# A change to a kernel

A Trainium2 kernel in raw Bass. Each change is traced through the code before it is run; then its result is given, and at the end why.

## The inputs

The reference program's inputs, by name, type and shape:

~~~text
x: float32 [6250, 256]
src: int32 [100000]
dst: int32 [100000]
L0_gnn_Wl1: float32 [256, 256]
L0_gnn_Wr1: float32 [256, 256]
L0_gnn_att1: float32 [4, 64]
L0_gnn_b1: float32 [256]
L0_gnn_Wl2: float32 [256, 256]
L0_gnn_Wr2: float32 [256, 256]
L0_gnn_att2: float32 [4, 64]
L0_gnn_b2: float32 [256]
L1_gnn_W: float32 [8, 256, 32]
L1_gnn_a: float32 [8, 64]
~~~

## The kernel

This version passes the check below. Parts that the changes do not touch are left out, as marked.

~~~python
from contextlib import ExitStack
import concourse.bass as bass
from concourse import mybir
P = 128
GI = 16
Q = 4
K4 = GI // Q
ATT0 = K4 - 1
D = 256
ROW = D + 8
WIN = 9 * GI - 1
BIG = 1e30
SLOPE = 0.2
EPS = 1e-5
ALU = mybir.AluOpType
ACT = mybir.ActivationFunctionType
AX = mybir.AxisListType
F32 = mybir.dt.float32
BF16 = mybir.dt.bfloat16
I32 = mybir.dt.int32
DVE = mybir.EngineType.DVE
PE = mybir.EngineType.PE
def sizes(n_nodes, n_edges):
    tiles = -(-n_nodes // P)
    chunks = n_edges // P + 1
    while (chunks + tiles - 1) % (2 * GI):
        chunks += 1
    return tiles, chunks, chunks + tiles - 1
def cut(n):
    blocks = next(b for b in range(1, n + 1) if n % b == 0 and n // b <= P)
    return blocks, n // blocks
def gnn_program(nc, x, src, dst, wl1, wr1, att1, b1, wl2, wr2, att2, b2, w_gat, a_gat, out):
    N = out.shape[0]
    CHUNKS = dst.shape[0]
    TILES = x.shape[0] // P
    ITEMS = CHUNKS + TILES - 1
    NG = ITEMS // GI
    NB, BS = cut(ITEMS)
    CB, CS = cut(CHUNKS)
    assert NG % 2 == 0 and NG >= 4 and N % P and TILES >= 4
    FB = 4
    LAST = N - (TILES - 1) * P
    tab = [nc.dram_tensor(f"table{l}", (TILES * P, ROW), F32, kind="Internal").ap() for l in range(3)]
    hx_dram = nc.dram_tensor("hx_dram", (TILES * P, D), F32, kind="Internal").ap()
    idx_dram = nc.dram_tensor("idx_dram", (NG, P, GI), I32, kind="Internal").ap()
    rel_dram = nc.dram_tensor("rel_dram", (ITEMS, P), BF16, kind="Internal").ap()
    key_dram = nc.dram_tensor("key_dram", (ITEMS * P + 2,), F32, kind="Internal").ap()
    flag_dram = nc.dram_tensor("flag_dram", (ITEMS, 4 * P), F32, kind="Internal").ap()
    with ExitStack() as ctx:
        def sb(name, shape, dt=F32):
            return ctx.enter_context(nc.sbuf_tensor(name, shape, dt))
        def psum(name, shape):
            return ctx.enter_context(nc.psum_tensor(name, shape, F32))
        def sem(name):
            return ctx.enter_context(nc.semaphore(name))
        x3 = sb("x3", [P, TILES, 3, D], BF16)
# ... lines 57 to 60 left out
        G = sb("gathered", [P, 2, GI, ROW])
# ... lines 62 to 64 left out
        ident = sb("ident", [P, P])
# ... lines 66 to 72 left out
        DT = sb("DT", [P, 2, GI * P], BF16)
# ... lines 74 to 78 left out
        reluT = sb("reluT", [P, 5, D])
# ... lines 80 to 98 left out
        g_at = [0]
        def in_g(*shape):
            words = 1
            for n in shape:
                words *= n
            a = G[:].rearrange("p b i r -> p (b i r)")[:, g_at[0]:g_at[0] + words]
            g_at[0] += words
            return a if len(shape) == 1 else a.rearrange("p (a c) -> p a c", a=shape[0])
        W = sb("W", [P, 2, 544])
        attb = sb("attb", [P, 2, D])
        bias = sb("bias", [P, D])
        ident_b = in_g(P // 2).bitcast(BF16)
        minus_b = in_g(P // 2).bitcast(BF16)
        hbuf = in_g(4, D)
        hT = in_g(2, D)
        zsum = in_g(2, 8)
        own = in_g(4, ROW)
        res = in_g(8, D)
        xr, r1, zs, ex = (res[:, 2 * n:2 * n + 2, :] for n in range(4))
        tmp = in_g(8, D)
        nd = in_g(6, 4 * TILES)
        att_pos = nd.rearrange("p s n -> p (s n)")[:, 0:D]
        small = in_g(32, 8).rearrange("p (s b) k -> p s b k", s=4)
        assert g_at[0] <= 2 * GI * ROW
        xls = sb("xls", [P, 2, ROW])
        pool_pad = sb("pool_pad", [P, 8])
        pZ = psum("pZ", [P, 2, 512])
        pS = psum("pS", [P, 4, 512])
        pL = psum("pL", [P, 512])
        pM = psum("pM", [P, 512])
        pX, pR = pS[:, 0:2], pS[:, 2:4]
        at = [0]
        def carve(words):
            a = acc_mem[:, at[0]:at[0] + words]
            at[0] += words
            assert at[0] <= acc_mem.shape[1]
            return a
# ... lines 136 to 145 left out
        KI = max(ITEMS, P)
# ... lines 147 to 167 left out
        w_in = sem("w_in")
# ... lines 169 to 178 left out
        xls_ready = sem("xls_ready")
        xr_ready = sem("xr_ready")
# ... lines 181 to 185 left out
        s3_step = sem("s3_step")
        p0_ready = sem("p0_ready")
        p1_ready = sem("p1_ready")
        sub1_done = sem("sub1_done")
        sub2_done = sem("sub2_done")
        self_z = sem("self_z")
        self_relu = sem("self_relu")
        self_scored = sem("self_scored")
        sum_ready = sem("sum_ready")
        merge_in = sem("merge_in")
        merge_exp = sem("merge_exp")
        node_step = sem("node_step")
        bias_step = sem("bias_step")
        stat_step = sem("stat_step")
# ... lines 200 to 202 left out
        o_ready = sem("o_ready")
# ... lines 204 to 209 left out
        acc_read = sem("acc_read")
# ... lines 211 to 221 left out
        att_ready = sem("att_ready")
# ... lines 223 to 247 left out
        def heads(l):
            return 8 if l == 2 else 4
        def landed_need(l, gh):
            return (gh + (l * (NG // 2) + 1)) * 16
        def tally():
            seen = []
            def of(signal):
                return next((c for c in seen if c[0] is signal), None)
            def up(signal, n=1):
                c = of(signal)
                if c is None:
                    c = [signal, 0]
                    seen.append(c)
                c[1] += n
                return c[1]
            def settle(eng, *signals):
                for signal in signals or [c[0] for c in seen]:
                    c = of(signal)
                    if c and c[1]:
                        eng.sem_inc(signal, -c[1])
                        c[1] = 0
            def state():
                return [c[1] for c in seen if c[1]]
# ... lines 271 to 284 left out
        def weighed(i, b, second, late):
            if i < GI // 2:
                return (b, i + GI // 2) if late else None
            return (1 - b, i - GI // 2) if second else None
        def take(eng, *counts):
            for signal, n in counts:
                if n:
                    eng.sem_inc(signal, -n)
        HALF = [(TILES + 1) // 2, TILES // 2]
        QUARTER = [(TILES + 3 - b) // 4 for b in range(4)]
        EIGHTH = [(TILES + 7 - b) // 8 for b in range(8)]
        def tiles(eng, *parts, ring=2, apart=0):
            deepest = max(lag for _, lag in parts)
            def step(j, bit):
                for f, lag in parts:
                    b = (bit - lag) % ring
                    h = j + (bit - lag - b) // ring
                    t = h * ring + b
                    if not static(j) or 0 <= t < TILES:
                        f(t, b, h)
            lead = max(1 + (deepest + ring - 1) // ring, apart // ring)
            for t in range(ring * lead):
                step(t // ring, t % ring)
            with eng.Fori(lead, TILES // ring) as j:
                for bit in range(ring):
                    step(j, bit)
            for t in range(TILES // ring * ring, TILES + deepest):
                step(t // ring, t % ring)
        def pair(t):
            return 1 if static(t) and t == TILES - 1 else 2
        def by_two(b, h):
            return b % 2, h * 4 + b // 2
        def by_four(b, h):
            return b % 4, h * 2 + b // 4
        def static(v):
            return isinstance(v, int)
        def per_h(ap, H):
            return ap[:, 0:GI * H].rearrange("p (h i) -> p i h", h=H)
        def by_turn(ap, H):
            return ap.rearrange("p (a h k) -> p a h k", a=Q, h=8)[:, :, 0:H, :]
        def heads_first(row):
            return row.rearrange("o (a h k) -> o h k a", a=Q, h=8)[:, 0:4]
        def in_turns(ap):
            return ap.rearrange("o h (k a) -> o h k a", a=Q)
        def relu_slot(i):
            return reluT[:, 4 if i % (2 * Q) == Q else i % Q, :]
        def part(t, n):
            return x3[:, bass.ds(t, 1), n, :].rearrange("p o c -> p (o c)")
        def att_column(q):
            return attpad[:, q, ATT0:ATT0 + 4 * K4].rearrange("p (h k) -> p h k", k=K4)[:, :, 0]
        def turned_block(k):
            return (pL, pM)[k // FB][:, k % FB * BS:(k % FB + 1) * BS]
        def z_slot(i):
            return pZ[:, i % 2, 0:D]
        @block.sync
        def _(sp):
# ... lines 341 to 364 left out
            def attention_blocks(l):
                att = (att1, att2)[l]
                with nc.allow_non_contiguous_dma(reason="256 attention weights as columns"):
                    for h in range(4):
                        r, q = h % 2, h // 2
                        sp.dma_start(attpad[r * 64:(r + 1) * 64, q, ATT0 + K4 * h:ATT0 + 1 + K4 * h],
                                     att[h:h + 1, :].rearrange("o c -> c o")).then_inc(att_in, 16)
            def rows(t):
                return bass.ds(t * P, P)
            def node_loads(l, *more):
# ... lines 375 to 390 left out
                def store(t, b, h):
                    T = t + l * TILES
                    if l == 3:
                        sp.wait_ge(h_ready, t + (2 * TILES + 1))
                        if static(t) and t == TILES - 1:
                            sp.dma_start(out[t * P:N, :], hbuf[0:LAST, b % 4, :]).then_inc(out_stored[b % 4], 16)
                        else:
                            sp.dma_start(out[rows(t), :], hbuf[:, b % 4, :]).then_inc(out_stored[b % 4], 16)
                        return
                    sp.wait_ge(xls_ready, T + 1)
                    sp.dma_start(tab[l][rows(t), :], xls[:, b % 2, :]).then_inc(stored[b % 2], 16)
                def keep(t, b, h):
                    sp.wait_ge(h_ready, t + (TILES + 1))
                    sp.dma_start(hx_dram[rows(t), :], hbuf[:, b % 4, :]).then_inc(hx_stored[b % 4], 16)
# ... lines 405 to 413 left out
            def group_loads(l):
                H = heads(l)
# ... lines 416 to 486 left out
        def _(pool):
# ... lines 488 to 496 left out
            for b in range(NB):
                for to, frm in ((g_dst, dst), (g_src, src)):
                    nc.gpsimd.indirect_dma_start(
                        out=to[:, b, :], out_offset=None, in_=frm,
                        in_offset=bass.IndirectOffsetOnAxis(ap=ki[0:BS, 0, b:b + 1], axis=0)).then_inc(pre_gather, 16)
            def carry_wait(word=0):
                nc.gpsimd.tensor_tensor(pool_pad[:, word:word + 1], zeros[:, 0:1], zeros[:, 0:1], ALU.add)
            def node_pool(l):
                def clear(t, b, h):
                    if not (static(t) and t == 0 and l == 1):
                        pool.wait_ge(acc_zero, t + (l - 1) * TILES)
                    pool.wait_ge(acc_read, t + ((l - 1) * TILES + 1))
                    carry_wait(1)
                    if l == 2:
                        nc.gpsimd.tensor_copy(s3[:, bass.ds(t, 1), :, :].rearrange("p o s c -> p (o s c)"),
                                              zeros[:, 0:1].to_broadcast([P, 3 * WIN])).then_inc(s3_zero, 1)
                    nc.gpsimd.tensor_copy(acc[:, bass.ds(t, 1), :].rearrange("p o r -> p (o r)"),
                                          zeros[:, 0:1].to_broadcast([P, ROW])).then_inc(acc_zero, 1)
                def rest(t, b, h):
                    if not (static(t) and t == 0):
                        pool.wait_ge(split_done, t)
                    pool.wait_ge(xr_ready, t + 1)
                    carry_wait(2)
                    nc.gpsimd.tensor_tensor(r1[:, b, :], xr[:, b, :], part(t, 0), ALU.subtract).then_inc(rest_done, 1)
                def low(t, b, h):
                    pool.wait_ge(middle_done, t + 1)
                    carry_wait(3)
                    nc.gpsimd.tensor_tensor(part(t, 2), r1[:, b, :], part(t, 1), ALU.subtract).then_inc(split_done, 1)
                def later_rest(t, b, h):
                    if not static(t) or t >= OWN:
                        rest(t, b, h)
                def later_low(t, b, h):
                    if not static(t) or t >= OWN:
                        low(t, b, h)
                def residual(t, b, h):
                    pool.wait_ge(res_in[b], (h + (l - 2) * EIGHTH[b] + 1) * 16)
                    pool.wait_ge(acc_read, t + ((l - 1) * TILES + 1))
                    nc.gpsimd.tensor_tensor(tmp[:, b, :], tmp[:, b, :], res[:, b, :], ALU.add).then_inc(sum_ready, 1)
                if l == 2:
                    pool.wait_ge(edge_done, 2)
                if l == 0:
                    tiles(pool, (later_low, 2), (later_rest, 1), apart=8)
                elif l == 1:
                    tiles(pool, (clear, 0))
                elif l == 2:
                    tiles(pool, (residual, 0), (clear, 0), ring=8)
                else:
                    tiles(pool, (residual, 0), ring=8)
                    return
                pool.wait_ge(mm_done, (l + 1) * TILES)
                if l == 0:
                    pool.wait_ge(split_done, TILES)
                if l < 2:
                    pool.wait_ge(self_ready, (l + 1) * TILES)
                if l > 0:
                    pool.wait_ge(h_ready, l * TILES)
                if l == 2:
                    for b in range(4):
                        pool.wait_ge(hx_stored[b], 16 * QUARTER[b])
                for b in range(2):
                    pool.wait_ge(stored[b], 16 * HALF[b] * (l + 1))
            def gathers(l):
                nc.gpsimd.sem_inc(slots_free, (2 * GI, 2 * GI - 7, 1)[l])
                def body(gh, b):
                    pool.wait_ge(idx_in[b], 16)
                    take(pool, (idx_in[b], 16))
                    for i in range(GI):
                        if l < 2 or i % 4 == 0:
                            pool.wait_ge(slots_free, 1)
                            take(pool, (slots_free, 1))
                        nc.gpsimd.indirect_dma_start(
                            out=G[:, b, i, :], out_offset=None, in_=tab[l],
                            in_offset=bass.IndirectOffsetOnAxis(ap=idx[:, b, i:i + 1], axis=0)).then_inc(landed[b][i], 16)
                pool.addr_align(256, max_nops=0)
                with pool.Fori(0, NG // 2) as j:
# ... lines 572 to 578 left out
        def _(act):
# ... lines 580 to 599 left out
            def node_act(l):
                def exponent(t, b, h):
                    act.wait_ge(o_ready, t + 1)
                    if not (static(t) and t < 2):
                        act.wait_ge(h_ready, t - 1)
                    nc.scalar.activation(ex[:, b, :], tmp[:, b, :], ACT.Exp).then_inc(elu_exp, 1)
                def normal(t, b, h):
                    act.wait_ge(var_ready, t + ((l - 2) * TILES + 1))
                    b4, h4 = by_four(b, h)
                    if not (static(t) and t < 4):
                        if l == 2:
                            act.wait_ge(h_turned, t + (l * TILES - 3))
                            act.wait_ge(hx_stored[b4], h4 * 16)
                        else:
                            act.wait_ge(out_stored[b4], h4 * 16)
                    nc.scalar.activation(hbuf[:, b4, :], tmp[:, b, :], ACT.Identity, scale=small[:, 3, b, 0:1],
                                         bias=small[:, 3, b, 1:2]).then_inc(h_ready, 1)
                def root(t, b, h):
                    if b % 2:
                        return
                    n = pair(t)
                    act.wait_ge(mean_ready, n)
                    take(act, (mean_ready, n))
                    nc.scalar.activation(small[:, 3, b:b + n, 2], small[:, 1, b:b + n, 1], ACT.Sqrt, bias=eps_col[:]).then_inc(std_ready, 1)
                def turned(t, b, h):
                    b, h = by_two(b, h) if l == 2 else (b, h)
                    act.wait_ge(h_turned, t + (l * TILES + 1))
                    if not (l == 0 and static(t) and t < 2):
                        act.wait_ge(mm_done, t + (l * TILES - 1))
                    nc.scalar.activation(hT[:, b, :], pZ[:, b, 0:D], ACT.Copy).then_inc(ht_ready, 1)
                def products(t, b, h):
                    T = t + l * TILES
# ... lines 632 to 644 left out
                    width = ROW if l == 2 else D + 4
                    nc.scalar.activation(xls[:, b, 0:width], pX[:, b, 0:width], ACT.Copy).then_inc(xls_ready, 1)
                    if l == 0:
                        nc.scalar.activation(xr[:, b, :], pR[:, b, 0:D], ACT.Copy)
                        nc.scalar.activation(part(t, 0), pR[:, b, 0:D], ACT.Copy).then_inc(xr_ready, 1)
                def middle(t, b, h):
                    act.wait_ge(rest_done, t + 1)
                    nc.scalar.activation(part(t, 1), r1[:, b, :], ACT.Copy).then_inc(middle_done, 1)
                def part0(t, b, h):
                    act.wait_ge(mm_done, t + (TILES + 1))
                    nc.scalar.activation(part(t, 0), pR[:, b, 0:D], ACT.Copy).then_inc(p0_ready, 1)
                def part1(t, b, h):
                    act.wait_ge(sub1_done, t + 1)
                    nc.scalar.activation(part(t, 1), pR[:, b, 0:D], ACT.Copy).then_inc(p1_ready, 1)
                def part2(t, b, h):
                    act.wait_ge(sub2_done, t + 1)
                    nc.scalar.activation(part(t, 2), pR[:, b, 0:D], ACT.Copy).then_inc(xr_ready, 1)
                def self_rise(t, b, h):
                    act.wait_ge(self_z, t + 1)
                    if not (static(t) and t < 2):
                        act.wait_ge(self_scored, t - 1)
                    nc.scalar.activation(reluT[:, b, :], pL[:, 0:D], ACT.Relu).then_inc(self_relu, 1)
                def merge(t, b, h):
                    late = EARLY - 1 if l == 1 else EARLY - 2
                    if static(t) and t in (0, late):
                        part = slice(0, 4 * EARLY) if t == 0 else slice(4 * EARLY, 4 * TILES)
                        act.wait_ge(merge_in, 2 * l - (1 if t == 0 else 0))
                        for k in range(2):
                            ins = nc.scalar.activation(nd[:, 3 + k, part], nd[:, 3 + k, part], ACT.Exp)
                        ins.then_inc(merge_exp, 1)
                if l == 0:
                    tiles(act, (turned, 0), (products, 1), (middle, 2), (indices, 0), apart=APART)
                elif l == 1:
                    tiles(act, (merge, 0), (part0, 3), (turned, 2), (products, 3), (part1, 3), (self_rise, 4), (exponent, 0), (part2, 3))
                elif l == 2:
                    tiles(act, (merge, 0), (normal, 6), (root, 4), (products, 7), (turned, 6), ring=8)
                else:
                    tiles(act, (normal, 6), (root, 4), ring=8)
            def edge_act(l):
                H = heads(l)
                def linear(r):
                    if l == 2:
                        nc.scalar.activation(per_h(lin, 8), G[:, r, :, D:ROW], ACT.Copy).then_inc(lin_ready, 1)
                    else:
                        nc.scalar.activation(by_turn(lin[:], 8), G[:, r, :, D:ROW].rearrange("p (k a) h -> p a h k", a=Q), ACT.Copy).then_inc(lin_ready, 1)
                up, settle, state = tally()
                def body(gh, b, first, second, late):
                    c = 1 - b
                    for i in range(GI):
# ... lines 694 to 699 left out
                        if second and i == 0:
                            act.wait_ge(logits_done, up(logits_done))
                            nc.scalar.activation(cT[:], pL[:, 0:P], ACT.Copy).then_inc(logits_ready, 1)
                            nc.scalar.activation(first_row[:, 0:1], DT[:, c, 0:1], ACT.Copy).then_inc(logits_copied, 1)
                        if second and i == 6:
                            act.wait_ge(dif_turned, up(dif_turned))
                            if l == 2:
                                nc.scalar.activation(G[:, c, :, D:ROW], per_h(pM[:, P:2 * P], H), ACT.Exp).then_inc(ex_ready, 1)
                            else:
                                nc.scalar.activation(G[:, c, :, D:D + H].rearrange("p (k a) h -> p a h k", a=Q), by_turn(pM[:, P:2 * P], H),
# ... lines 710 to 743 left out
        def _(pe):
# ... lines 745 to 752 left out
            def row_turn(bank, colf):
                for b in range(NB):
                    mm = nc.tensor.transpose(bank[0:1, b // FB, (b % FB) * BS:(b % FB + 1) * BS], colf(b), ident[0:BS, 0:BS])
                return mm
            def block_turn(tile):
                for k in range(NB):
                    mm = nc.tensor.transpose(turned_block(k), tile[:, k, :], ident[0:BS, 0:BS])
                return mm
            row_turn(pX, lambda b: kf[0:BS, b:b + 1]).then_inc(pre_pe, 1)
            pe.wait_ge(pre_act, 1)
            def indices(t, b, h):
                if static(t) and t == REL_TURNED:
                    pe.wait_ge(pre_v, PV_REL)
                    block_turn(rel).then_inc(pre_pe, 1)
                if static(t) and t == SRC_TURNED:
                    pe.wait_ge(pre_act, 2)
                    block_turn(srcf).then_inc(pre_pe, 1)
                if static(t) and t == LAST_TURNED:
                    pe.wait_ge(pre_v, PV_FLAG)
                    pe.wait_ge(pre_act, 3)
                    block_turn(lastf).then_inc(pre_pe, 1)
            def node_pe(l):
# ... lines 775 to 780 left out
                def turn_h(t, b, h):
                    T = t + l * TILES
                    if l == 0:
                        pe.wait_ge(h_in[b], (h + 1) * 16)
                    else:
                        pe.wait_ge(h_ready, t + ((l - 1) * TILES + 1))
                    if not (l == 0 and static(t) and t < 2):
                        pe.wait_ge(ht_ready, T - 1)
                    two = b % 2
                    for q in range(2):
                        mm = nc.tensor.transpose(pZ[:, two, q * P:(q + 1) * P], hbuf[:, b, q * P:(q + 1) * P], ident[:])
                    mm.then_inc(h_turned, 1)
                def products(t, b, h):
                    T = t + l * TILES
                    b = b % 2
                    pe.wait_ge(ht_ready, T + 1)
                    if not (l == 0 and static(t) and t < 2):
                        pe.wait_ge(xls_ready, T - 1)
                    if l < 2 and not (l == 0 and static(t) and t < 2):
                        pe.wait_ge(xr_ready, T - 1)
                    width = 272 if l == 2 else D + 4
                    for q in range(2):
                        mm = nc.tensor.matmul(pX[:, b, 0:width], hT[:, b, q * P:(q + 1) * P], W[:, q, 0:width],
                                              start=(q == 0), stop=(q == 1))
                    if l < 2:
                        for q in range(2):
                            mm = nc.tensor.matmul(pR[:, b, 0:D], hT[:, b, q * P:(q + 1) * P], W[:, q, D + 4:2 * D + 4],
                                                  start=(q == 0), stop=(q == 1))
                    mm.then_inc(mm_done, 1)
                def rest1(t, b, h):
                    pe.wait_ge(p0_ready, t + 1)
                    nc.tensor.matmul(pR[:, b, 0:D], minus_b, part(t, 0), start=False, stop=True,
                                     skip_group_check=True).then_inc(sub1_done, 1)
                def rest2(t, b, h):
                    pe.wait_ge(p1_ready, t + 1)
                    nc.tensor.matmul(pR[:, b, 0:D], minus_b, part(t, 1), start=False, stop=True,
                                     skip_group_check=True).then_inc(sub2_done, 1)
                def self_sum(t, b, h):
                    pe.wait_ge(xr_ready, t + (TILES + 1))
                    pe.wait_ge(xls_ready, t + (TILES + 1))
                    if not (static(t) and t == 0):
                        pe.wait_ge(self_relu, t)
                    for q in range(2):
                        half = slice(q * P, (q + 1) * P)
                        for n in range(3):
                            nc.tensor.matmul(pL[:, half], x3[:, bass.ds(t, 1), n, half].rearrange("p o c -> p (o c)"), ident_b,
                                             start=(n == 0), stop=False)
                        mm = nc.tensor.matmul(pL[:, half], xls[:, b, half], ident[:], is_transpose=True, start=False, stop=True)
                    mm.then_inc(self_z, 1)
                def self_score(t, b, h):
                    pe.wait_ge(self_relu, t + 1)
                    if static(t) and t == 0:
                        pe.wait_ge(att_ready, 2)
                    pe.wait_ge(self_ready, t + TILES)
                    for q in range(2):
                        mm = nc.tensor.matmul(pM[:, 0:4], reluT[:, b, q * P:(q + 1) * P], att_column(q), start=(q == 0), stop=(q == 1))
                    mm.then_inc(self_scored, 1)
                if l == 0:
                    tiles(pe, (turn_h, 0), (products, 1), (indices, 0), apart=APART)
                elif l == 1:
                    tiles(pe, (self_sum, 4), (rest1, 3), (products, 2), (rest2, 3), (self_score, 4), (turn_h, 1))
                else:
                    tiles(pe, (products, 1), (turn_h, 0), ring=4)
            def edge_pe(l):
                H = heads(l)
                if l != 1:
                    pe.wait_ge(split_done, TILES + l // 2)
                if l < 2:
                    pe.wait_ge(xr_ready, (l + 1) * TILES)
                    pe.wait_ge(self_ready, (l + 1) * TILES)
                    pe.wait_ge(att_ready, l + 1)
                up, settle, state = tally()
                settled = {3: wg_done, 4: added, 5: relu_done, 7: scan_done, 9: carry_ready, 10: dif_ready, 11: dt_ready, 12: fx_ready, 13: lin_ready,
# ... lines 854 to 859 left out
                    def load_tiles():
                        tk.extend(nc.values_load_multi_w_load_instructions(
                            t_row[0:1, bass.ds(k0 + len(tk), 4)], engines=(PE,), min_val=0, max_val=TILES - 1,
                            skip_runtime_bounds_check_because="t_k is a tile number by construction")[1])
# ... lines 864 to 889 left out
                    def scores(k, more):
                        pe.wait_ge(relu_done, up(relu_done, more))
                        for q in range(2):
                            for a in range(Q):
                                nc.tensor.matmul(pL[a * (P // Q):(a + 1) * (P // Q), 0:P], attpad[:, q, ATT0 - k:ATT0 - k + P // Q],
                                                 relu_slot(Q * k + a)[:, q * P:(q + 1) * P], start=(k == 0 and q == 0), stop=False)
# ... lines 896 to 951 left out
        def _(dve):
            v = nc.vector
            n_pre = [0]
            def pre(ins, mark=None):
                n_pre[0] += 1
                ins.then_inc(pre_v, 1)
                dve.wait_ge(pre_v, n_pre[0])
                assert mark is None or mark == n_pre[0], (mark, n_pre[0])
# ... lines 960 to 1024 left out
            def clear_sums():
                dve.wait_ge(pre_flag, 16)
                dve.wait_ge(pre_rel, 16)
                dve.wait_ge(pre_act, 4)
                pre(v.memset(acc_mem[:, 0:TILES * ROW], 0.0), PV_END)
            n_w = [0]
            def wlink(ins):
                n_w[0] += 1
                ins.then_inc(w_step, 1)
                dve.wait_ge(w_step, n_w[0])
            def column_sums(l, q, s):
                H = heads(l)
                o = D + 8 * s
                wtmp = tmp[:, 0, :] if l == 0 else wtmp1
                wlink(v.tensor_tensor(wtmp, W[:, q, 0:D], attb[:, s, :], ALU.mult))
                wlink(v.tensor_reduce(W[:, q, o:o + H], wtmp.rearrange("p (h c) -> p h c", h=H), AX.X, ALU.add))
                if l < 2:
                    wlink(v.tensor_scalar(W[:, q, o:o + H], W[:, q, o:o + H], SLOPE, None, ALU.mult))
            def first_weights():
                dve.wait_ge(w_in, W_IN[0])
                for q in range(2):
                    column_sums(0, q, 0)
                v.tensor_scalar(att_pos, attb[:, 0, :], 1.0 - SLOPE, None, ALU.mult).then_inc(w_ready, 1)
            def identities():
                v.tensor_copy(ident_b, ident[:])
                v.tensor_scalar(minus_b, ident[:], -1.0, None, ALU.mult).then_inc(w_ready, 1)
            def scale_attention(l):
                dve.wait_ge(att_in, 64 * (l + 1))
                v.tensor_scalar(attpad[:], attpad[:], 1.0 - SLOPE, None, ALU.mult).then_inc(att_ready, 1)
            def node_dve(l):
                H = heads(l - 1)
                HT = H * TILES
# ... lines 1057 to 1059 left out
                def dlink(ins):
                    n_den[0] += 1
                    ins.then_inc(den_step, 1)
                    dve.wait_ge(den_step, n_den[0])
# ... lines 1064 to 1085 left out
                def hv(ap):
                    return ap.rearrange("p (h c) -> p h c", h=H)
                def of_tile(ap, t):
                    return ap[:, bass.ds(t, 1), :].rearrange("p o h -> p (o h)").unsqueeze(2).to_broadcast([P, H, D // H])
                def combine(t, b, h):
                    merged(t, b, h)
                    if static(t) and t == EARLY - 1:
                        denominators(slice(EARLY, TILES), 1)
                def merged_two(t, b, h):
# ... lines 1095 to 1098 left out
                    def by_head(ap):
                        return ap.rearrange("p n (h c) -> p n h c", h=H)
                    def spread_heads(ap):
                        return ap[:, bass.ds(t, n), :].unsqueeze(3).to_broadcast([P, n, H, D // H])
# ... lines 1103 to 1105 left out
                    if l == 3:
                        v.tensor_tensor(by_head(tmp[:, of, :]), by_head(num), spread_heads(rd), ALU.mult).then_inc(acc_read, n)
                    else:
                        b4, h4 = by_four(b, h)
# ... lines 1110 to 1113 left out
                        v.tensor_tensor(mine, mine, spread_heads(wx), ALU.mult)
                        v.tensor_tensor(by_head(tmp[:, of, :]), by_head(num), spread_heads(wn), ALU.mult).then_inc(node_step, n)
                        dve.wait_ge(node_step, t + ((l - 1) * TILES + n))
                        v.tensor_tensor(tmp[:, of, :], tmp[:, of, :], rows, ALU.add).then_inc(bias_step, n)
                        dve.wait_ge(bias_step, t + n)
                        v.tensor_tensor(tmp[:, of, :], tmp[:, of, :], bias[:].unsqueeze(1).to_broadcast([P, n, D]), ALU.add).then_inc(acc_read, n)
                    if static(t) and t == EARLY - 2:
                        denominators(slice(EARLY, TILES), 1)
                def merged(t, b, h):
# ... lines 1123 to 1128 left out
                    if l == 3:
                        v.tensor_tensor(hv(to), hv(num), of_tile(rd, t), ALU.mult).then_inc(acc_read, 1)
                        return
                    dve.wait_ge(own_in[b], (h + (l - 1) * (HALF[b] if b < 2 else 0) + 1) * 16)
                    v.tensor_tensor(hv(own[:, b, 0:D]), hv(own[:, b, 0:D]), of_tile(wx, t), ALU.mult)
                    v.tensor_tensor(hv(to), hv(num), of_tile(wn, t), ALU.mult).then_inc(node_step, 1)
                    dve.wait_ge(node_step, t + ((l - 1) * TILES + 1))
                    v.tensor_tensor(to, to, own[:, b, 0:D], ALU.add).then_inc(acc_read, 1)
                    if l == 1:
                        dve.wait_ge(acc_read, t + 1)
                        v.tensor_tensor(to, to, bias[:], ALU.add).then_inc(o_ready, 1)
                        if static(t) and t == 2:
                            scale_attention(1)
                def stats(t, b, h):
                    dve.wait_ge(sum_ready, t + ((l - 2) * TILES + 1))
                    if not (static(t) and t < 8):
                        dve.wait_ge(h_ready, t + ((l - 1) * TILES - 7))
                    v.bn_stats(small[:, 0, b, 0:6], tmp[:, b, :]).then_inc(stat_step, 1)
                    dve.wait_ge(stat_step, 1)
                    v.bn_aggr(small[:, 1, b, 0:2], small[:, 0, b, 0:6]).then_inc(mean_ready, 1)
                    take(dve, (stat_step, 1))
                def finish(t, b, h):
                    if b % 2:
                        return
                    n = pair(t)
                    dve.wait_ge(std_ready, 1)
                    take(dve, (std_ready, 1))
                    to = small[:, 3, b:b + n, :]
                    v.reciprocal(to[:, :, 0], to[:, :, 2]).then_inc(rstd_step, 1)
                    dve.wait_ge(rstd_step, 1)
                    take(dve, (rstd_step, 1))
                    v.scalar_tensor_tensor(to[:, :, 1], small[:, 1, b:b + n, 0], -1.0, to[:, :, 0], ALU.mult, ALU.mult).then_inc(var_ready, n)
                def elu(t, b, h):
                    dve.wait_ge(elu_exp, t + 1)
                    if not (static(t) and t < 2):
                        dve.wait_ge(h_turned, t + (l * TILES - 1))
                    v.tensor_scalar(ex[:, b, :], ex[:, b, :], 1.0, -1.0, ALU.min, ALU.add).then_inc(elu_step, 1)
                    dve.wait_ge(elu_step, t + 1)
                    v.scalar_tensor_tensor(hbuf[:, b, :], tmp[:, b, :], 0.0, ex[:, b, :], ALU.max, ALU.add).then_inc(h_ready, 1)
                def self_add(t, b, h):
                    dve.wait_ge(self_scored, t + 1)
                    dve.wait_ge(xls_ready, t + (TILES + 1))
                    mine = selfs[:, bass.ds(t, 1), :].rearrange("p o h -> p (o h)")
                    v.tensor_tensor(mine, pM[:, 0:4], mine, ALU.add).then_inc(self_ready, 1)
                def self_score(t, b, h):
                    T = t
                    dve.wait_ge(xls_ready, T + 1)
                    dve.wait_ge(xr_ready, T + 1)
                    z = zs[:, b, :]
                    v.tensor_tensor(z, xls[:, b, 0:D], xr[:, b, :], ALU.add).then_inc(self_step, 1)
                    dve.wait_ge(self_step, T * 3 + 1)
                    v.scalar_tensor_tensor(z, z, 0.0, att_pos, ALU.max, ALU.mult).then_inc(self_step, 1)
                    dve.wait_ge(self_step, T * 3 + 2)
                    v.tensor_reduce(zsum[:, b, 0:4], z.rearrange("p (h c) -> p h c", h=4), AX.X, ALU.add).then_inc(self_step, 1)
                    dve.wait_ge(self_step, T * 3 + 3)
                    v.tensor_tensor(selfs[:, bass.ds(t, 1), :].rearrange("p o h -> p (o h)"), zsum[:, b, 0:4], xls[:, b, D:D + 4],
                                    ALU.add).then_inc(self_ready, 1)
                def own_rest(t, b, h):
                    if static(t) and t < OWN:
                        if t > 1:
                            dve.wait_ge(split_done, t - 1)
                        v.tensor_tensor(r1[:, b, :], xr[:, b, :], part(t, 0), ALU.subtract).then_inc(rest_done, 1)
                def own_low(t, b, h):
                    if static(t) and t < OWN:
                        dve.wait_ge(middle_done, t + 1)
                        v.tensor_tensor(part(t, 2), r1[:, b, :], part(t, 1), ALU.subtract).then_inc(split_done, 1)
                if l == 1:
                    identities()
                if l > 0:
                    denominators(slice(0, EARLY), 0)
                if l == 0:
                    tiles(dve, (self_score, 0), (own_low, 2), (own_rest, 0), (indices, 0), apart=APART)
                elif l == 1:
                    tiles(dve, (combine, 0), (elu, 1), (self_add, 4))
                else:
                    tiles(dve, (finish, 6), (merged_two, 0), (stats, 4), ring=8)
                if l == 2:
                    def rows_of(n):
                        return s3[:, :, n, GI - 1:WIN].rearrange("p t (h i) -> p t h i", i=GI)[:, :, :, 0]
                    def slink(ins, n):
                        ins.then_inc(s3_step, 1)
                        dve.wait_ge(s3_step, n)
                    dve.wait_ge(xls_ready, 3 * TILES)
                    dve.wait_ge(s3_zero, TILES)
                    slink(v.tensor_copy(rows_of(0), s_all), 1)
# ... lines 1214 to 1217 left out
            def edge_dve(l):
                H = heads(l)
                RW = H * (GI + 1)
                HG = P
                def by_head(row):
                    return row[0:1, 0:RW].rearrange("o (h k) -> o h k", h=H)
# ... lines 1224 to 1227 left out
                def spread(b):
                    dve.wait_ge(relb_in[b], 16)
                    v.tensor_scalar(DT[:, b, :], DT[:, b, :], iota_part[:, 0:1], None, ALU.is_equal).then_inc(dt_ready, 1)
                    take(dve, (relb_in[b], 16))
                spread(0)
                if l == 0:
                    clear_sums()
                    dve.wait_ge(xr_ready, TILES)
                    dve.wait_ge(xls_ready, TILES)
                    pre(v.tensor_copy(pS[:, :, IOTA:IOTA + P], iota_row[:].unsqueeze(1).to_broadcast([P, 4, P])))
# ... lines 1238 to 1243 left out
                    def load_tiles(n):
                        tq.update(zip(range(n, n + 4), nc.values_load_multi_w_load_instructions(
                            t_row[0:1, bass.ds(k0 + (n - 3 * GI // 2 - 4), 4)], engines=(DVE,), min_val=0, max_val=TILES - 1,
                            skip_runtime_bounds_check_because="t_k is a tile number by construction")[1]))
                    def acc_at(n):
                        return acc[:, bass.ds(tq[n], 1), :].rearrange("p o r -> p (o r)")
                    def link(ins):
                        up(dve_link)
                        ins.then_inc(dve_link, 1)
                    def linked():
                        if up(dve_link, 0):
                            dve.wait_ge(dve_link, up(dve_link, 0))
                    def add(n):
                        dve.wait_ge(seg_done, up(seg_done))
                        linked()
                        link(v.tensor_tensor(acc_at(n), acc_at(n), pS[:, n % 4, 0:ROW], ALU.add))
# ... lines 1260 to 1361 left out
PV_CMP, PV_COL, PV_REL, PV_FLAG, PV_END = 7, 12, 23, 29, 30
OWN = 6
REL_TURNED, REL_COPIED, REL_STORED = OWN + 11, OWN + 11, OWN + 12
SRC_TURNED, SRC_COPIED, SHIFTED = OWN + 13, OWN + 13, OWN + 16
FLAGS = OWN + 18
FLAGS_STORED, LAST_TURNED, LAST_COPIED = FLAGS + 11, FLAGS + 10, FLAGS + 10
APART = FLAGS + 12
W_IN = [48, 112, 192]
W_STEPS = [6, 12, 20]
EARLY = 4
IOTA = 288
def kernel(**inputs):
# ... lines 1374 to 1379 left out
    tiles, chunks, _ = sizes(n, e)
# ... lines 1381 to 1391 left out
    aps = [nc.dram_tensor(f"in_{k}", a.shape, mybir.dt.from_np(a.dtype), kind="ExternalInput").ap() for k, a in arrays.items()]
    out = nc.dram_tensor("out_0", (n, D), F32, kind="ExternalOutput").ap()
# ... lines 1394 to 1397 left out
~~~

## The check

Each version is built for the chip and then run in the instruction-level simulator with its race detector on. The run must end, and the outputs must be finite and agree with the reference within bounds. A version can fail by a data race, a semaphore race, a deadlock, NaN or inf, wrong values, a read of memory that it has not written, or a refusal by the build. The simulator fills memory that was never written with NaN and refuses most reads of bytes that still belong to an earlier tile.

## Change 1, to the kernel above

~~~diff
--- before.py
+++ after.py
@@ -107,7 +107,6 @@
         W = sb("W", [P, 2, 544])
         attb = sb("attb", [P, 2, D])
         bias = sb("bias", [P, D])
-        ident_b = in_g(P // 2).bitcast(BF16)
         minus_b = in_g(P // 2).bitcast(BF16)
         hbuf = in_g(4, D)
         hT = in_g(2, D)
@@ -117,7 +116,7 @@
         xr, r1, zs, ex = (res[:, 2 * n:2 * n + 2, :] for n in range(4))
         tmp = in_g(8, D)
         nd = in_g(6, 4 * TILES)
-        att_pos = nd.rearrange("p s n -> p (s n)")[:, 0:D]
+        att_pos = tmp[:, 7, :]
         small = in_g(32, 8).rearrange("p (s b) k -> p s b k", s=4)
         assert g_at[0] <= 2 * GI * ROW
         xls = sb("xls", [P, 2, ROW])
@@ -189,8 +188,6 @@
         sub1_done = sem("sub1_done")
         sub2_done = sem("sub2_done")
         self_z = sem("self_z")
-        self_relu = sem("self_relu")
-        self_scored = sem("self_scored")
         sum_ready = sem("sum_ready")
         merge_in = sem("merge_in")
         merge_exp = sem("merge_exp")
@@ -532,12 +529,23 @@
                     pool.wait_ge(res_in[b], (h + (l - 2) * EIGHTH[b] + 1) * 16)
                     pool.wait_ge(acc_read, t + ((l - 1) * TILES + 1))
                     nc.gpsimd.tensor_tensor(tmp[:, b, :], tmp[:, b, :], res[:, b, :], ALU.add).then_inc(sum_ready, 1)
+                def biased(t, b, h):
+                    pool.wait_ge(acc_read, t + 1)
+                    nc.gpsimd.tensor_tensor(tmp[:, b, :], tmp[:, b, :], bias[:], ALU.add).then_inc(o_ready, 1)
+                def self_sum(t, b, h):
+                    pool.wait_ge(p0_ready, t + 1)
+                    pool.wait_ge(xls_ready, t + (TILES + 1))
+                    if not (static(t) and t < 2):
+                        pool.wait_ge(self_ready, t + (TILES - 1))
+                    nc.gpsimd.tensor_tensor(zs[:, b, :], xls[:, b, 0:D], xr[:, b, :], ALU.add).then_inc(self_z, 1)
+                if l == 1:
+                    pool.wait_ge(w_in, W_IN[1])
                 if l == 2:
                     pool.wait_ge(edge_done, 2)
                 if l == 0:
                     tiles(pool, (later_low, 2), (later_rest, 1), apart=8)
                 elif l == 1:
-                    tiles(pool, (clear, 0))
+                    tiles(pool, (biased, 0), (clear, 0), (self_sum, 4))
                 elif l == 2:
                     tiles(pool, (residual, 0), (clear, 0), ring=8)
                 else:
@@ -652,6 +660,9 @@
                     nc.scalar.activation(part(t, 1), r1[:, b, :], ACT.Copy).then_inc(middle_done, 1)
                 def part0(t, b, h):
                     act.wait_ge(mm_done, t + (TILES + 1))
+                    if not (static(t) and t < 2):
+                        act.wait_ge(self_z, t - 1)
+                    nc.scalar.activation(xr[:, b, :], pR[:, b, 0:D], ACT.Copy)
                     nc.scalar.activation(part(t, 0), pR[:, b, 0:D], ACT.Copy).then_inc(p0_ready, 1)
                 def part1(t, b, h):
                     act.wait_ge(sub1_done, t + 1)
@@ -659,11 +670,6 @@
                 def part2(t, b, h):
                     act.wait_ge(sub2_done, t + 1)
                     nc.scalar.activation(part(t, 2), pR[:, b, 0:D], ACT.Copy).then_inc(xr_ready, 1)
-                def self_rise(t, b, h):
-                    act.wait_ge(self_z, t + 1)
-                    if not (static(t) and t < 2):
-                        act.wait_ge(self_scored, t - 1)
-                    nc.scalar.activation(reluT[:, b, :], pL[:, 0:D], ACT.Relu).then_inc(self_relu, 1)
                 def merge(t, b, h):
                     late = EARLY - 1 if l == 1 else EARLY - 2
                     if static(t) and t in (0, late):
@@ -675,7 +681,7 @@
                 if l == 0:
                     tiles(act, (turned, 0), (products, 1), (middle, 2), (indices, 0), apart=APART)
                 elif l == 1:
-                    tiles(act, (merge, 0), (part0, 3), (turned, 2), (products, 3), (part1, 3), (self_rise, 4), (exponent, 0), (part2, 3))
+                    tiles(act, (merge, 0), (part0, 3), (turned, 2), (products, 3), (part1, 3), (exponent, 0), (part2, 3))
                 elif l == 2:
                     tiles(act, (merge, 0), (normal, 6), (root, 4), (products, 7), (turned, 6), ring=8)
                 else:
@@ -815,30 +821,10 @@
                     pe.wait_ge(p1_ready, t + 1)
                     nc.tensor.matmul(pR[:, b, 0:D], minus_b, part(t, 1), start=False, stop=True,
                                      skip_group_check=True).then_inc(sub2_done, 1)
-                def self_sum(t, b, h):
-                    pe.wait_ge(xr_ready, t + (TILES + 1))
-                    pe.wait_ge(xls_ready, t + (TILES + 1))
-                    if not (static(t) and t == 0):
-                        pe.wait_ge(self_relu, t)
-                    for q in range(2):
-                        half = slice(q * P, (q + 1) * P)
-                        for n in range(3):
-                            nc.tensor.matmul(pL[:, half], x3[:, bass.ds(t, 1), n, half].rearrange("p o c -> p (o c)"), ident_b,
-                                             start=(n == 0), stop=False)
-                        mm = nc.tensor.matmul(pL[:, half], xls[:, b, half], ident[:], is_transpose=True, start=False, stop=True)
-                    mm.then_inc(self_z, 1)
-                def self_score(t, b, h):
-                    pe.wait_ge(self_relu, t + 1)
-                    if static(t) and t == 0:
-                        pe.wait_ge(att_ready, 2)
-                    pe.wait_ge(self_ready, t + TILES)
-                    for q in range(2):
-                        mm = nc.tensor.matmul(pM[:, 0:4], reluT[:, b, q * P:(q + 1) * P], att_column(q), start=(q == 0), stop=(q == 1))
-                    mm.then_inc(self_scored, 1)
                 if l == 0:
                     tiles(pe, (turn_h, 0), (products, 1), (indices, 0), apart=APART)
                 elif l == 1:
-                    tiles(pe, (self_sum, 4), (rest1, 3), (products, 2), (rest2, 3), (self_score, 4), (turn_h, 1))
+                    tiles(pe, (rest1, 3), (products, 2), (rest2, 3), (turn_h, 1))
                 else:
                     tiles(pe, (products, 1), (turn_h, 0), ring=4)
             def edge_pe(l):
@@ -1046,7 +1032,7 @@
                     column_sums(0, q, 0)
                 v.tensor_scalar(att_pos, attb[:, 0, :], 1.0 - SLOPE, None, ALU.mult).then_inc(w_ready, 1)
             def identities():
-                v.tensor_copy(ident_b, ident[:])
+                v.tensor_scalar(att_pos, attb[:, 0, :], 1.0 - SLOPE, None, ALU.mult)
                 v.tensor_scalar(minus_b, ident[:], -1.0, None, ALU.mult).then_inc(w_ready, 1)
             def scale_attention(l):
                 dve.wait_ge(att_in, 64 * (l + 1))
@@ -1135,8 +1121,6 @@
                     dve.wait_ge(node_step, t + ((l - 1) * TILES + 1))
                     v.tensor_tensor(to, to, own[:, b, 0:D], ALU.add).then_inc(acc_read, 1)
                     if l == 1:
-                        dve.wait_ge(acc_read, t + 1)
-                        v.tensor_tensor(to, to, bias[:], ALU.add).then_inc(o_ready, 1)
                         if static(t) and t == 2:
                             scale_attention(1)
                 def stats(t, b, h):
@@ -1166,10 +1150,15 @@
                     dve.wait_ge(elu_step, t + 1)
                     v.scalar_tensor_tensor(hbuf[:, b, :], tmp[:, b, :], 0.0, ex[:, b, :], ALU.max, ALU.add).then_inc(h_ready, 1)
                 def self_add(t, b, h):
-                    dve.wait_ge(self_scored, t + 1)
+                    dve.wait_ge(self_z, t + 1)
+                    z = zs[:, b, :]
+                    v.scalar_tensor_tensor(z, z, 0.0, att_pos, ALU.max, ALU.mult).then_inc(self_step, 1)
+                    dve.wait_ge(self_step, t * 2 + (3 * TILES + 1))
+                    v.tensor_reduce(zsum[:, b, 0:4], z.rearrange("p (h c) -> p h c", h=4), AX.X, ALU.add).then_inc(self_step, 1)
+                    dve.wait_ge(self_step, t * 2 + (3 * TILES + 2))
                     dve.wait_ge(xls_ready, t + (TILES + 1))
                     mine = selfs[:, bass.ds(t, 1), :].rearrange("p o h -> p (o h)")
-                    v.tensor_tensor(mine, pM[:, 0:4], mine, ALU.add).then_inc(self_ready, 1)
+                    v.tensor_tensor(mine, zsum[:, b, 0:4], mine, ALU.add).then_inc(self_ready, 1)
                 def self_score(t, b, h):
                     T = t
                     dve.wait_ge(xls_ready, T + 1)
@@ -1199,7 +1188,7 @@
                 if l == 0:
                     tiles(dve, (self_score, 0), (own_low, 2), (own_rest, 0), (indices, 0), apart=APART)
                 elif l == 1:
-                    tiles(dve, (combine, 0), (elu, 1), (self_add, 4))
+                    tiles(dve, (combine, 0), (elu, 1), (self_add, 5))
                 else:
                     tiles(dve, (finish, 6), (merged_two, 0), (stats, 4), ring=8)
                 if l == 2:
~~~

### Trace

1. Hunks in order.
 - `ident_b` leaves the G carve, so every later `in_g` name drops 64 words.
 - `att_pos` becomes `tmp[:, 7, :]` instead of part of `nd`.
 - `self_relu` and `self_scored` go.
 - Pool gains `biased` (tmp, bias, `o_ready`), `self_sum` (xls, xr, zs, `self_z`) and a `w_in` wait at l = 1.
 - ACT `part0` gains a `self_z` wait and a copy pR to xr.
 - ACT `self_rise` (pL, reluT) goes.
 - PE `self_sum` and `self_score` (pL, pM, x3, reluT, attpad) go.
 - `identities` writes `att_pos` in place of `ident_b`.
 - DVE `merged` loses the bias add.
 - DVE `self_add` takes over the score (zs, zsum, `self_step`) and moves from lag 4 to lag 5.

2. Addresses. The carve is minus_b 0-63, hbuf 64-1087, hT 1088-1599, zsum 1600-1615, own 1616-2671, res 2672-4719, tmp 4720-6767. Slot 7 of tmp is 6512-6767, inside G[:, 1, 8..9]. Is G free when `identities` writes there, at the start of `node_dve(1)`? DVE must have passed its own `add`s, each behind `seg_done`, the sums over the gathered rows. The tail of `edge_dve` is left out, so nothing is held against this write. At l = 1, ring 2, tmp is otherwise used at slots 0 and 1 only, so slot 7 survives until the last `self_add`.

3. Does `self_add` read `att_pos` stale? The Trainium skill's Vector engine page says that a same-engine read after write is not safe without a semaphore. `denominators` follows `identities`, and `dlink` does `dve.wait_ge(den_step, n_den[0])` on later DVE work; `self_add` also waits on its producers. Its own chain uses `self_step`: layer 0 leaves 3*TILES; t = 0 waits 3*TILES+1 and +2, t = 1 waits +3 and +4. The counts match two increments per tile.

4. Bias on Pool. `biased(t)` waits `acc_read, t + 1`; the DVE add of `own` increments it once per tile, so t = 0 needs 1. `pool.wait_ge(w_in, W_IN[1])` covers the load of `bias`. ACT `exponent(t)` waits `o_ready, t + 1`, and DVE `elu(t)` waits `elu_exp`. `combine(t+2)` rewrites the slot after `elu(t)` on the same queue, so Pool's write and ACT's read are ordered before it. The reload of `bias` and `attb` for layer 2 is left out.

5. The ring of two for xr, zs and xls. `part0(2)` waits `self_z` >= 1, so `self_sum(0)` has read xr slot 0. On ACT, `products(2)` writes xls slot 0 after that wait. `self_sum(2)` waits `self_ready` >= TILES+1, so `self_add(0)` is done with zs slot 0. `self_sum` waits `p0_ready`, attached to the second of two ACT copies; that queue is strict FIFO, so xr is written first. All operands are SBUF for Pool, so no PSUM rule is touched. The pR reads in `part0` precede `p0_ready`, which gates `rest1` on the same bank.

6. Deadlock, middle step s. ACT `part0(s-3)` needs `self_sum(s-5)`, which is in Pool step s-1. That needs `part0(s-5)` from ACT step s-2 and `self_add(s-7)` from DVE step s-2. That in turn needs `self_sum(s-7)` from Pool step s-3. ACT `exponent(s)` needs `biased(s)`, behind `combine(s)`; DVE's earlier `self_add(s-6)` needs Pool step s-2. Every edge points to finished work. In the last trips, `self_add(TILES-1)` at DVE step TILES+4 needs `self_sum(TILES-1)` at Pool step TILES+3, which has its inputs. No cycle appears.

7. The removed PE block took waits with it. Old `self_sum` began with `pe.wait_ge(xr_ready, t + (TILES + 1))`. At layer 1 `xr_ready` is incremented by `part2`, behind `sub2_done`, behind `rest2`. So the old `self_z`, and through it `self_ready`, came after `rest2(t)`. What did that protect? `rest1` and `rest2` read `minus_b`, which lies in G. In the new carve it is words 0-63, inside G[:, 0, 0, :].

8. Who overwrites those words next? `gathers(1)`, whose first DMA is `out=G[:, b, i, :]` with b = 0, i = 0, words 0-263. `slots_free` is credited by Pool itself with 2*GI-7 = 25, so slot 0 needs no outside release. The remaining gates are the end of `node_pool(1)` and `idx_in[0]`.
 - `mm_done, 2*TILES`: `products(TILES-1)` runs at PE step TILES+1, `rest1` and `rest2` of that tile at step TILES+2. It does not cover them.
 - `h_ready, TILES`: from `elu(TILES-1)`, earlier than the products.
 - `self_ready, 2*TILES`: `self_add(TILES-1)` waits `self_z`, from Pool `self_sum(TILES-1)`, which waits `p0_ready` TILES and `xls_ready` 2*TILES. Both come before `part1` and `part2` of the last tile on ACT.
 - `stored[b]`: behind `xls_ready` 2*TILES, the same point.

9. Does any of these reach `rest2(TILES-1)` by another path? `xls_ready` 2*TILES is raised in ACT `products(TILES-1)`, before `part1(TILES-1)`. The preceding ACT step ended with `part2(TILES-2)`, which covers `rest2` only up to tile TILES-2. No later `part0` exists. `rest1(TILES-1)` needs `p0_ready` and raises only `sub1_done`; `rest2(TILES-1)` needs `p1_ready` and raises only `sub2_done`, consumed by ACT for `xr_ready`. Pool at l = 1 waits on neither `sub2_done` nor `xr_ready`. `idx_in` comes from SP's index load, whose own waits are in the left-out `group_loads`; no printed line ties it to `xr_ready`.

10. So the DMA write of G[:, 0, 0, 0:264] and the last PE reads of `minus_b` have no order. Timing usually favours PE: Pool's add and three DVE operations follow `p0_ready`, while the two matmuls and two copies are short. Values would likely be right, but the order is not made by a semaphore.

11. Other removed waits. `att_ready` >= 2 is still taken in `edge_pe`: `pe.wait_ge(att_ready, l + 1)`. pL and pM lose users only. `edge_pe(1)` still waits `xr_ready` 2*TILES for x3, which does not hold back Pool.

12. Weighing. Counts, ring reuse and progress hold. The fault met first is the gather into slot (0, 0) against the last tile's `rest1` and `rest2` reading `minus_b`, unordered by every printed gate. An unseen SP wait before the index load could still close it. The forecast is a report from the race detector.

Verdict before the run: it fails with a data race (chance of passing: 24 in 100).

### Result

The version failed with a data race.

~~~text
RaceCondition: Single-core race (core 0)
WRITE(gathered) without proper synchronization with prior op READ(gathered) which is PE instruction #10290, but this WRITE is only synchronized with PE instructions through #10288. The current op is SDMA packets on SWDGE queue 0 (qPoolDynamic) engines 0,1,2,3,4,5,6,7,8,9,10,11,12,13,14,15 (#848 on engine 0).
Prior Instruction I-11135 :  PE Matmult wait:S[p1_ready]>=49 out=[dt.float32@pS_set+1024:[[2048, 128], [1, 256]]] in=[dt.bfloat16@x3_set+37120:[[37632, 128], [1, 256]], dt.bfloat16@gathered_set:[[16896, 128], [1, 128]]] start_tensor_calc=False stop_tensor_calc=True tile_size=(128, 128) tile_position=(0, 0)  update:S[sub2_done]++1
Current Instruction I-2263 :  PL DMACopy out=[dt.float32@gathered_set:[[8448, 128], [1, 264]]] in=[dt.float32@table1_set:[[264, 6272], [1, 264]], dt.int32@idx_set:[[32, 128], [1, 1]], R[Pool_last_index_2261]] queue=qPoolDynamic mode=Copy oob_is_err=True cce_op=AluOpType.bypass single_packet=False ant_dge_precooked=False  update:S[landed0_0]+=16
~~~

## Trying a fix

Steps 7 to 10 found this fault: the cited PE matmul is `rest2` (`sub2_done`) of tile 48, reading `minus_b`; the write is the `gathers(1)` DMA on `landed0_0`. Pool must wait for all of `xr_ready`, which `part2` raises behind `sub2_done`, before it gathers.

~~~diff
--- before.py
+++ after.py
@@ -557,4 +557,5 @@
                 if l < 2:
                     pool.wait_ge(self_ready, (l + 1) * TILES)
+                    pool.wait_ge(xr_ready, (l + 1) * TILES)
                 if l > 0:
                     pool.wait_ge(h_ready, l * TILES)
~~~

`xr_ready` reaches 2*TILES only after `part2` of the last tile, which waits for `sub2_done`; Pool then gathers after every read of `minus_b`. At layer 0 the count TILES is already implied by `split_done`. No ACT or PE step before those counts needs Pool beyond its finished loop, so no deadlock is expected. The remaining risk is a later fault, likely around the left-out reloads of `bias` and `attb`, that this stop hid. Chance of passing: 86 in 100.

The patched version passed the check.

The pass confirms that the gather now follows the last read of `minus_b`; it was not run on a chip. "Pool must wait for all of `xr_ready`" is too strong: `rest2`'s own increment would order the read, so the patch also holds `gathers(1)` behind the last `part2` copy. `edge_pe` waits for that count anyway. The change is kept whole.

## Why change 1 failed

The Trainium skill's overview of the architecture gives the deciding rule: engines run in parallel and are ordered only through semaphores, so unsynchronised access to the same memory is a real hazard. Before the change, PE's `self_sum` waited for `xr_ready`, so `self_ready` carried that order to Pool. A chip is exposed too; whether the timing ever bites there was not run.

The trace in hindsight. Steps 7 to 9 decided it: the removed `xr_ready` wait, then each remaining Pool gate tested against `rest2` of the last tile. The remarks in step 10 that timing usually favours PE and that values would likely be right are guesses; no run shown tests them.

Step 9 left the SP index load in `group_loads` open; the message settles that no wait there covers this read. Steps 2, 3 and 4 rest in part on left-out lines: the tail of `edge_dve`, the body of `denominators` and the reload of `bias`. The patched version's pass reports no fault there in the simulator.

To carry over. When a block that waits is moved or removed, list what its dropped waits implied further down the chain, and check that the last readers of shared scratch are still ordered before the next write to those bytes, here a DMA.
